# A change to a kernel

A Trainium2 kernel in raw Bass. Each change is traced through the code before it is run; then its result is given, and at the end why.

## The inputs

The reference program's inputs, by name, type and shape:

~~~text
L0_attn_x: float32 [8, 512, 128]
L0_attn_Wq: float32 [128, 128]
L0_attn_Wk: float32 [128, 128]
L0_attn_Wv: float32 [128, 128]
L0_attn_Wbeta: float32 [128, 4]
L0_attn_Wo: float32 [128, 128]
L0_attn_g_norm: float32 [32]
L0_ffn_ln1_g: float32 [128]
L0_ffn_ln1_b: float32 [128]
L0_ffn_ln2_g: float32 [128]
L0_ffn_ln2_b: float32 [128]
L0_ffn_wq: float32 [128, 128]
L0_ffn_bq: float32 [128]
L0_ffn_wk: float32 [128, 128]
L0_ffn_bk: float32 [128]
L0_ffn_wv: float32 [128, 128]
L0_ffn_bv: float32 [128]
L0_ffn_wo: float32 [128, 128]
L0_ffn_bo: float32 [128]
L0_ffn_gate_w: float32 [128, 8]
L0_ffn_gate_b: float32 [8]
L0_ffn_w1: float32 [8, 128, 512]
L0_ffn_b1: float32 [8, 512]
L0_ffn_w2: float32 [8, 512, 128]
L0_ffn_b2: float32 [8, 128]
L1_attn_w_qkv: float32 [128, 3072]
L1_attn_w_out: float32 [1024, 128]
L1_attn_b_out: float32 [128]
L1_attn_ln_gamma: float32 [128]
L1_attn_ln_beta: float32 [128]
L1_ffn_w_freq_real: float32 [128, 128]
L1_ffn_w_freq_imag: float32 [128, 128]
L1_ffn_bias: float32 [128]
~~~

## The kernel

This version passes the check below. Parts that the changes do not touch are left out, as marked.

~~~python
from contextlib import ExitStack
import numpy as np
import concourse.bass as bass
from concourse import mybir
F32 = mybir.dt.float32
F16 = mybir.dt.float16
ALU = mybir.AluOpType
ACT = mybir.ActivationFunctionType
AX = mybir.AxisListType.X
P = 128
B, N, D = 8, 512, 128
NT = N // P
T = B * NT
# ... lines 14 to 23 left out
def wait_ge(eng, sem, value, apart=None):
    eng.wait_ge(sem, value)
    if apart is not None:
        eng.sem_inc(apart, 1)
# ... lines 28 to 30 left out
    def __init__(self, sem, per, credit=0, unit=1):
        self.sem, self.per, self.credit, self.unit = sem, per, credit, unit
    def made(self, it, k):
        return (it * self.per + (k + 1 + self.credit)) * self.unit
# ... lines 35 to 39 left out
        self.eng, self.sem, self.per, self.it, self.n = eng, sem, per, it, 0
    def did(self, ins):
        ins.then_inc(self.sem, 1)
        self.n += 1
    def settle(self, apart=None):
        wait_ge(self.eng, self.sem, self.it * self.per + self.n, apart)
    def close(self):
        assert self.n == self.per, (self.n, self.per)
def bc(ap, n):
    return ap.unsqueeze(len(ap.shape)).broadcast_to([*ap.shape, n])
HA, DA = 4, 32
CH = N // DA
LB = DA // 2
LN_EPS = 1e-5
RMS_EPS = 1e-5
NORM_GROUPS = ((0, 1), (1, 4), (4, B))
def over_chunks(mask):
    return mask[:, :].unsqueeze(1).broadcast_to([P, CH, DA])
def delta_front(nc, g, ins, scratch):
    with ExitStack() as ctx:
        sb = lambda name, shape: ctx.enter_context(nc.sbuf_tensor(name, shape, F32))
        sem = phase_semaphores(nc, ctx, "_a")
        pb = lambda name, *shape: ctx.enter_context(nc.psum_tensor(name + "_ps_a", [P, *shape], F32))
# ... lines 63 to 65 left out
        stats, mv = sb("stats_a", [P, T, 6]), sb("mv_a", [P, T, 2])
        var_eps, rstd, shift = sb("var_eps_a", [P, T]), sb("rstd_a", [P, T]), sb("shift_a", [P, T])
# ... lines 68 to 74 left out
        own, w_loaded, w_ready, built, zeroed = sem("own"), sem("w_a_loaded"), sem("w_ready"), sem("built"), sem("zeroed")
        eye, inv_ready = sem("inv_eye"), [sem(f"inv_ready{i}") for i in range(2)]
        x_loaded = [sem(f"x_loaded{b}") for b in range(B)]
        made = lambda name, per=1: Product(sem(name), per)
        moments, rstd_ready, shift_ready, xn_ready = made("moments"), made("rstd_ready"), made("shift_ready"), made("xn_ready", NT)
# ... lines 80 to 86 left out
        group_of = lambda b: [n for n, (first, end) in enumerate(NORM_GROUPS) if first <= b < end][0]
# ... lines 88 to 166 left out
            def did(ins_):
                ins_.then_inc(own, 1)
                mine[0] += 1
            def settle():
                dve.wait_ge(own, mine[0])
            def take_moments(n):
                first, end = NORM_GROUPS[n]
                for b in range(first, end):
                    dve.wait_ge(x_loaded[b], 16)
                    for k in range(b * NT, (b + 1) * NT):
                        did(dve.bn_stats(stats[:, k, :], g.x[:, k, :]))
                settle()
                for k in range(first * NT, end * NT):
                    did(dve.bn_aggr(mv[:, k, :], stats[:, k, :]))
                settle()
                tiles = slice(first * NT, end * NT)
                dve.tensor_scalar(var_eps[:, tiles], mv[:, tiles, 1], LN_EPS, None, ALU.add).then_inc(moments.sem, 1)
            def centre(n):
                tiles = slice(NORM_GROUPS[n][0] * NT, NORM_GROUPS[n][1] * NT)
                dve.wait_ge(rstd_ready.sem, rstd_ready.made(n, 0))
                dve.scalar_tensor_tensor(out=shift[:, tiles], in0=mv[:, tiles, 0], scalar=-1.0, in1=rstd[:, tiles],
                                         op0=ALU.mult, op1=ALU.mult).then_inc(shift_ready.sem, 1)
# ... lines 189 to 216 left out
            def normalise(b):
                k, q = g.rhs[:, b, :, DA:2 * DA], raw[:, b % 2, 0, :, :]
                dve.wait_ge(inv_norm_ready.sem, inv_norm_ready.made(b, 0))
                dve.tensor_tensor(k, raw[:, b % 2, 1, :, :], bc(inv_norm[:, b % 2, 1, :], DA), ALU.mult).then_inc(normed.sem, 1)
                dve.tensor_tensor(q, q, bc(inv_norm[:, b % 2, 0, :], DA), ALU.mult).then_inc(normed.sem, 1)
                dve.wait_ge(normed.sem, normed.made(b, 0))
                did(dve.transpose(g.kqT[:, b, :, 0, :], k))
                dve.wait_ge(normed.sem, normed.made(b, 1))
                settle()
                dve.transpose(g.kqT[:, b, :, 1, :], q).then_inc(kqT_ready.sem, 1)
# ... lines 227 to 281 left out
            def centre(b):
                act.wait_ge(shift_ready.sem, shift_ready.made(group_of(b), 0))
                if b >= 2:
                    act.wait_ge(xT_ps.sem, xT_ps.made(b - 2, 0))
                for k in range(NT):
                    tile = b * NT + k
                    act.activation(xn[:, b % 2, k, :], g.x[:, tile, :], ACT.Identity, bias=shift[:, tile:tile + 1],
                                   scale=rstd[:, tile:tile + 1]).then_inc(xn_ready.sem, 1)
# ... lines 290 to 384 left out
def delta_solve(nc, g, scratch):
    with ExitStack() as ctx:
        sb = lambda name, shape: ctx.enter_context(nc.sbuf_tensor(name, shape, F32))
        sem = phase_semaphores(nc, ctx, "_s")
        pb = lambda name: ctx.enter_context(nc.psum_tensor(name + "_ps_s", [P, 4, N], F32))
        y_bank, z_bank = pb("y"), pb("z")
        y, z, w = sb("y_s", [P, 2, CH, 2 * DA]), sb("z_s", [P, 2, CH, 2 * DA]), sb("w_s", [P, 2, CH, DA])
        weighted, cross, rhs = sb("weighted", [P, 2, CH, DA]), sb("cross_s", [P, 2, CH, DA]), sb("rhs_s", [P, 2, CH, 2 * DA])
        made = lambda name, per=1: Product(sem(name), per)
# ... lines 394 to 397 left out
        HC = CH // 2
# ... lines 399 to 477 left out
def delta_scan(nc, g):
    with ExitStack() as ctx:
        sb = lambda name, shape: ctx.enter_context(nc.sbuf_tensor(name, shape, F32))
        sem = phase_semaphores(nc, ctx, "_r")
        pb = lambda name: ctx.enter_context(nc.psum_tensor(name + "_ps_r", [P, B, DA], F32))
# ... lines 483 to 485 left out
        made = lambda name, per=1: Product(sem(name), per)
# ... lines 487 to 545 left out
def delta_out(nc, g, ins):
    with ExitStack() as ctx:
        sb = lambda name, shape: ctx.enter_context(nc.sbuf_tensor(name, shape, F32))
        sem = phase_semaphores(nc, ctx, "_o")
        out_bank = [ctx.enter_context(nc.psum_tensor(f"out{i}_ps_o", [P, NT, D], F32)) for i in range(2)]
# ... lines 551 to 553 left out
        w_loaded, wo_ready, own = sem("wo_a_loaded"), sem("wo_a_ready"), sem("own")
        made = lambda name, per=1: Product(sem(name), per)
# ... lines 556 to 580 left out
            def did(ins_):
                ins_.then_inc(own, 1)
                mine[0] += 1
                dve.wait_ge(own, mine[0])
# ... lines 585 to 590 left out
            def normalise(b):
                dve.wait_ge(inv_rms_ready.sem, inv_rms_ready.made(b, 0))
                did(dve.tensor_tensor(on[:, b % 2, :, :], o(b), bc(inv_rms[:, b % 2, :], DA), ALU.mult))
                if b >= 2:
                    dve.wait_ge(out_ps.sem, out_ps.made(b - 2, 0))
                dve.transpose(oT[:, b % 2, :, :], on[:, b % 2, :, :]).then_inc(oT_ready.sem, 1)
# ... lines 597 to 624 left out
        self.scale = float(width) ** -0.5
        assert len(pairs) * width <= SHIFT_ROW and HG * HEAD_ROWS == P and width <= HEAD_ROWS
HG = 4
HEAD_ROWS = P // HG
SHIFT_ROW = 96
RING = 4
EXP_LAG, PV_LAG, OUT_LAG = 2, 3, 4
TILES = HG * NT
L0_ATT = Attention("l0", 16, 8, ((0, 0), (0, 1), (0, 2), (1, 0), (1, 1), (2, 0)))
L1_ATT = Attention("l1", 32, 32, ((0, 0), (0, 1), (1, 0)))
def attention(nc, g, a, scratch, w_out, out, addend):
    W, M, U = a.width, a.total, a.groups
    with ExitStack() as ctx:
        sb = lambda name, shape, dt=F32: ctx.enter_context(nc.sbuf_tensor(f"{name}_{a.name}", shape, dt))
        sem = phase_semaphores(nc, ctx, "_" + a.name)
        pb = lambda name: ctx.enter_context(nc.psum_tensor(f"{name}_{a.name}", [P, N], F32))
        max_ps, exp_ps = [pb(f"max{i}") for i in range(2)], [pb(f"exp{i}") for i in range(3)]
        pv_bank, sums_bank, y_bank = pb("pv_bank"), pb("sums_bank"), pb("y_bank")
# ... lines 643 to 646 left out
        ones = sb("ones", [P, HEAD_ROWS])
        maxima = sb("maxima", [P, 2, NT, HG])
        shift = sb("shift", [TILES, 2, P], F16)
# ... lines 650 to 656 left out
        made = lambda name, per=1: Product(sem(name), per)
        max_tile = made("max_tile", TILES)
        max_taken = made("max_taken", TILES)
        maxT_ps, shift_ready = made("maxT_ps"), made("shift_ready")
# ... lines 661 to 715 left out
        def _(pool):
# ... lines 717 to 719 left out
            pool.affine_select(out=rows, in_=rows, compare_op=ALU.not_equal, fill=1.0, base=0,
                               pattern=[[0, RING], [-1, HG], [0, N]], channel_multiplier=1).then_inc(cleared, 1)
# ... lines 722 to 736 left out
        def _(dve):
# ... lines 738 to 743 left out
            def step(turn, s):
                n = turn * U + s
                for at in range(TILES):
# ... lines 747 to 765 left out
                    if at == TILES - 1 and s == OUT_LAG - 1 and exists(turn, s, OUT_LAG):
                        dve.wait_ge(y_ps.sem, y_ps.made(n - OUT_LAG, 0))
                        tiles = bass.ds((turn - 1) * NT, NT)
# ... lines 769 to 772 left out
        def _(act):
            def step(turn, s):
                n = turn * U + s
                for at in range(TILES):
                    if exists(turn, s, EXP_LAG):
# ... lines 778 to 781 left out
                        act.activation(probs[:, i, at // NT, at % NT, :], exp_ps[exp_bank(s, at)][:, :], ACT.Exp,
                                       scale=a.scale).then_inc(prob_tile.sem, 1)
# ... lines 784 to 791 left out
                    if at == 4 and exists(turn, s, 1):
                        act.wait_ge(maxT_ps.sem, maxT_ps.made(n - 1, 0))
                        act.activation(shift[:, (s - 1) % 2, :], sums_bank[0:TILES, 0:P], ACT.Copy,
                                       scale=-1.0).then_inc(shift_ready.sem, 1)
            stream(act, step)
        @block.tensor
        def _(pe):
            pe.wait_ge(cleared, 2)
            def step(turn, s):
                n = turn * U + s
                for at in range(TILES):
# ... lines 803 to 812 left out
                    if exists(turn, s, EXP_LAG):
# ... lines 814 to 816 left out
                        before = [t for t in range(at) if exp_bank(s, t) == exp_bank(s, at)]
                        if before:
                            pe.wait_ge(prob_tile.sem, prob_tile.made(m, before[-1]))
                        elif exists(turn, s, EXP_LAG + 1):
                            before = [t for t in range(TILES) if exp_bank(s - 1, t) == exp_bank(s, at)]
# ... lines 822 to 877 left out
HALVES = 2
# ... lines 879 to 883 left out
def attention_l0(nc, g, scratch):
    a = L0_ATT
    W, M, U, HH = a.width, a.total, a.groups, HG // HALVES
    assert U == RING and L0_ROWS < PAIR_ROWS and OUT_LAG <= U
    with ExitStack() as ctx:
        sb = lambda name, shape, dt=F32: ctx.enter_context(nc.sbuf_tensor(name + "_l0", shape, dt))
        sem = phase_semaphores(nc, ctx, "_l0")
        pb = lambda name, *shape: ctx.enter_context(nc.psum_tensor(name + "_l0", [P, *shape], F32))
# ... lines 892 to 896 left out
        maxima, shift = sb("maxima", [P, 2, HALVES, NT, HH]), sb("shift", [TILES, 2, P], F16)
# ... lines 898 to 903 left out
        made = lambda name, per=1: Product(sem(name), per)
        max_pair, max_taken = made("max_pair", L0_PAIRS), made("max_taken", L0_PAIRS)
        maxT_ps, shift_ready = made("maxT_ps"), made("shift_ready")
# ... lines 907 to 966 left out
        def _(pool):
            pool.memset(picks[:, :, :], 0.0).then_inc(picks_built, 1)
            pool.wait_ge(picks_built, 1)
            pool.affine_select(out=picks[:, :, :], in_=picks[:, :, :], compare_op=ALU.not_equal, fill=1.0, base=0,
                               pattern=[[-1, HH], [0, N]], channel_multiplier=1).then_inc(picks_built, 1)
        @block.vector
        def _(dve):
            dve.memset(pv_bank[:, :], 0.0).then_inc(cleared, 1)
            def step(turn, s):
                n = turn * U + s
                for p in range(L0_PAIRS):
# ... lines 978 to 991 left out
                    if p == 0 and closes_batch(turn, s, OUT_LAG + 2):
                        dve.wait_ge(y_ps.sem, turn - 1)
                        tiles = bass.ds((turn - 2) * NT, NT)
# ... lines 995 to 998 left out
        def _(act):
            def step(turn, s):
                n = turn * U + s
                for p in range(L0_PAIRS):
                    hh, k = p // NT, p % NT
                    for half in range(HALVES):
                        at = HALVES * p + half
                        if exists(turn, s, EXP_LAG):
# ... lines 1007 to 1010 left out
                            act.activation(probs[:, i, HALVES * hh + half, k, :], exp_ps[half][:, :], ACT.Exp,
                                           scale=a.scale).then_inc(prob_tile.sem, 1)
                        if at == 6 and exists(turn, s, 1):
                            act.wait_ge(maxT_ps.sem, maxT_ps.made(n - 1, 0))
                            act.activation(shift[:, (s - 1) % 2, :], misc[0:TILES, 0:P], ACT.Copy,
                                           scale=-1.0).then_inc(shift_ready.sem, 1)
# ... lines 1017 to 1105 left out
def prep_l0(nc, g, ins, scratch):
    a = L0_ATT
    with ExitStack() as ctx:
        sb = lambda name, shape, dt=F32: ctx.enter_context(nc.sbuf_tensor(name + "_c", shape, dt))
        sem = phase_semaphores(nc, ctx, "_c")
        pb = lambda name: ctx.enter_context(nc.psum_tensor(name + "_ps_c", [P, N], F32))
        znT_bank, qk_bank, v_bank = pb("znT"), [pb("q"), pb("k")], pb("v")
        w = sb("w", [P, 3, D])
        col = sb("col", [P, 4])
        bv = sb("bv", [P, D])
        stats, mv, var_eps, rstd = sb("stats", [P, NT, 6]), sb("mv", [P, NT, 2]), sb("var_eps", [P, 2, NT]), sb("rstd", [P, 2, NT])
        zn, hT = sb("zn", [P, NT, D]), sb("hT", [P, N])
# ... lines 1118 to 1123 left out
        own, own_z, w_loaded = sem("own"), sem("own_z"), sem("w_loaded")
        made = lambda name, per=1, credit=0, unit=1: Product(sem(name), per, credit, unit)
        moments, rstd_ready = made("moments", 2), made("rstd_ready", 2)
        zn_ready, znT_ps, hT_ready = made("zn_ready", NT), made("znT_ps", 1), made("hT_ready", 1)
# ... lines 1128 to 1161 left out
        def _(pool):
            pool.memset(v[:, :, :, :, a.width:L0_V], 1.0).then_inc(ones_built, 1)
            pool.wait_ge(w_loaded, 16 * 9)
            with pool.Fori(0, B) as b:
                for i in range(2):
                    pool.wait_ge(moments.sem, moments.made(b, i))
                    pool.tensor_tensor(rstd[:, i, :], var_eps[:, i, :], g.minus_half[:, 0:NT], ALU.pow).then_inc(rstd_ready.sem, 1)
                for k in range(NT):
                    pool.wait_ge(zn_ready.sem, zn_ready.made(b, k))
# ... lines 1171 to 1173 left out
        def _(dve):
            dve.wait_ge(w_loaded, 16 * 9)
            dve.sem_inc(v_ready.sem, NT)
            def moments_of(rows, me, i):
                for k in range(NT):
                    me.did(dve.bn_stats(stats[:, k, :], rows(k)))
                me.settle(g.passed)
                for k in range(NT):
                    me.did(dve.bn_aggr(mv[:, k, :], stats[:, k, :]))
                me.settle()
                dve.tensor_scalar(var_eps[:, i, :], mv[:, :, 1], LN_EPS, None, ALU.add).then_inc(moments.sem, 1)
# ... lines 1185 to 1187 left out
            def normalise_x(b):
                me = Own(dve, own_z, 3 * NT, b)
                dve.wait_ge(rstd_ready.sem, rstd_ready.made(b, 0))
                for k in range(NT):
                    me.did(dve.tensor_scalar(g.z[:, b * NT + k, :], g.x[:, b * NT + k, :], mv[:, k, 0:1], rstd[:, 0, k:k + 1],
                                             ALU.subtract, ALU.mult))
                me.settle(g.passed)
                moments_of(lambda k: g.z[:, b * NT + k, :], me, 1)
            def normalise_z(b, first=False):
                dve.wait_ge(rstd_ready.sem, rstd_ready.made(b, 1))
                if not first:
                    dve.wait_ge(znT_ps.sem, znT_ps.made(b - 1, 0))
                for k in range(NT):
                    dve.tensor_scalar(zn[:, k, :], g.z[:, b * NT + k, :], mv[:, k, 0:1], rstd[:, 1, k:k + 1],
                                      ALU.subtract, ALU.mult).then_inc(zn_ready.sem, 1)
            def step(b, i, ahead):
                dve.wait_ge(znT_ps.sem, znT_ps.made(b, 0))
                dve.tensor_scalar(hT[:, :], znT_bank[:, :], col[:, 0:1], col[:, 1:2], ALU.mult, ALU.add).then_inc(hT_ready.sem, 1)
                if ahead:
                    normalise_x(b + 1)
                for s in range(2):
                    dve.wait_ge(qk_ps.sem, qk_ps.made(b, s))
                    dve.tensor_scalar(qk[:, s, :], qk_bank[s][:, :], col[:, 2 + s:3 + s], None, ALU.add).then_inc(qk_sb.sem, 1)
# ... lines 1211 to 1219 left out
                dve.tensor_tensor(qk[:, :, :], qk[:, :, :], parts[:, i, :, 0, :], ALU.subtract).then_inc(rest.sem, 1)
# ... lines 1221 to 1223 left out
                dve.tensor_tensor(parts[:, i, :, 2, :], qk[:, :, :], parts[:, i, :, 1, :], ALU.subtract).then_inc(part2.sem, 1)
            moments_of_x(0)
            normalise_x(0)
            normalise_z(0, first=True)
# ... lines 1228 to 1244 left out
        def _(pe):
            pe.wait_ge(w_loaded, 16 * 9)
            def transposes(b):
                for k in range(NT):
                    pe.wait_ge(zn_ready.sem, zn_ready.made(b, k))
                    ins = pe.transpose(znT_bank[:, k * P:(k + 1) * P], zn[:, k, :], g.ident[:, :])
                ins.then_inc(znT_ps.sem, 1)
            def projections(b):
                pe.wait_ge(hT_ready.sem, hT_ready.made(b, 0))
                for s in range(2):
                    pe.matmul(qk_bank[s][:, :], w[:, s, :], hT[:, :], start=True, stop=True).then_inc(qk_ps.sem, 1)
                pe.wait_ge(v_ready.sem, v_ready.made_before(b, NT - 1))
                for k in range(NT):
                    ins = pe.matmul(v_bank[:, k * D:(k + 1) * D], hT[:, k * P:(k + 1) * P], w[:, 2, :], start=True, stop=True)
# ... lines 1259 to 1264 left out
E_, F_ = 8, 512
FT = F_ // P
ROUTES = T + E_
# ... lines 1268 to 1270 left out
def moe(nc, g, ins, scratch):
    I32, U32 = mybir.dt.int32, mybir.dt.uint32
    with ExitStack() as ctx:
        sb = lambda name, shape, dt=F32: ctx.enter_context(nc.sbuf_tensor(name + "_e", shape, dt))
        sem = phase_semaphores(nc, ctx, "_e")
        pb = lambda name: ctx.enter_context(nc.psum_tensor(name + "_ps_e", [P, N], F32))
        zT_bank, mid_bank = [pb(f"zT{i}") for i in range(2)], [pb(f"mid{i}") for i in range(2)]
        midT_bank, y_bank = [pb(f"midT{i}") for i in range(2)], [pb(f"y{i}") for i in range(2)]
        logits_bank, rank_bank = y_bank
        w1, w2 = sb("w1", [P, E_, F_]), sb("w2", [P, E_, FT, D])
        b1, b2 = sb("b1", [P, E_, F_]), sb("b2", [P, E_, D])
        gate_w, gate_b, col = sb("gate_w", [P, E_]), sb("gate_b", [P, E_]), sb("col", [P, 2])
# ... lines 1283 to 1296 stand in the diff
        table, tails = sb("table", [P, 2, ROUTES], I32), sb("tails", [P, E_], I32)
        got = sb("got", [P, SLOTS, ROW])
        oneT, mid = sb("oneT", [P, 2, P]), sb("mid", [P, 2, F_])
        midT, y = sb("midT", [P, 2, FT, P]), sb("y", [P, DEPTH, D])
        back = sb("back", [P, 2, NT, D])
# ... lines 1302 to 1308 stand in the diff
        tail_ready = sem("tail_ready")
        got_in = [sem(f"got_in{s}") for s in range(SLOTS)]
        oneT_ps, oneT_sb, mid_ps, mid_sb = made("oneT_ps"), made("oneT_sb"), made("mid_ps"), made("mid_sb")
        midT_ps, midT_sb, y_ps, y_sb = made("midT_ps"), made("midT_sb"), made("y_ps"), made("y_sb")
        y_out = [sem(f"y_out{s}") for s in range(DEPTH)]
        back_in, added = [sem(f"back_in{s}") for s in range(2)], made("added")
        def fill_tails(eng, experts):
            eng.wait_ge(tail_ready, 1)
# ... lines 1317 to 1322 stand in the diff
            sp.dma_start(gate_w[:, :], ins["L0_ffn_gate_w"]).then_inc(w_loaded, 16)
            sp.dma_start(gate_b[:, :], ins["L0_ffn_gate_b"].partition_broadcast(P)).then_inc(w_loaded, 16)
            for n, name in enumerate(("ln2_g", "ln2_b")):
                sp.dma_start(col[:, n:n + 1], ins["L0_ffn_" + name].rearrange("(p a) -> p a", a=1)).then_inc(w_loaded, 16)
            sp.dma_start(w1[:, :, :], ins["L0_ffn_w1"].rearrange("e p f -> p e f")).then_inc(experts_in, 16)
# ... lines 1328 to 1336 left out
            sp.wait_ge(scattered, 16 * T)
# ... lines 1338 to 1353 left out
        def _(pool):
            pool.iota(rows[:, :, D:ROW].bitcast(I32).rearrange("p k o -> p (k o)"), pattern=[[P, T]], base=0,
                      channel_multiplier=1).then_inc(ids_ready, 1)
            pool.memset(zeros[:, :, :], 0.0).then_inc(zeros_ready, 1)
            pool.wait_ge(zeros_ready, 1)
            pool.iota(zeros[:, :, D:ROW].bitcast(I32).rearrange("p k o -> p (k o)"), pattern=[[P, 2 * E_]], base=B * N,
                      channel_multiplier=1).then_inc(zeros_ready, 1)
            pool.memset(ones[:, :], 1.0).then_inc(built, 1)
            pool.memset(upto[:, :, :], 1.0).then_inc(built, 1)
            pool.wait_ge(built, 2)
            pool.affine_select(out=below[:, :], in_=ones[:, :], compare_op=ALU.is_gt, fill=0.0, base=0, pattern=[[1, P]],
                               channel_multiplier=-1).then_inc(built, 1)
# ... lines 1366 to 1388 stand in the diff
            for i in range(ROUTES):
                pool.wait_ge(y_sb.sem, y_sb.made(i, 0))
                pool.wait_ge(got_in[i % SLOTS], 16 * (i // SLOTS + 1))
                ids = got[:, i % SLOTS, D:ROW].bitcast(U32)
                pool.indirect_dma_start(out=scratch.by_token[:, :], out_offset=bass.IndirectOffsetOnAxis(ids, 0),
                                        in_=y[:, i % DEPTH, :], in_offset=None).then_inc(y_out[i % DEPTH], 16)
        @block.vector
        def _(dve):
            mine = [0]
            def did(ins_):
                ins_.then_inc(own, 1)
# ... lines 1400 to 1429 stand in the diff
                did(dve.tensor_tensor(logits[:, :, :], logits[:, :, :], bc(best[:, :], E_), ALU.is_equal))
                settle()
                did(dve.tensor_tensor(logits[:, :, :], logits[:, :, :], pref[:, :, :], ALU.mult))
# ... lines 1433 to 1460 stand in the diff
                settle()
                did(dve.tensor_reduce(tiles[:, :], over[:, :, :], AX, ALU.add))
                settle()
                did(dve.tensor_tensor(part[:, :, :], tiles[:, :].unsqueeze(1).broadcast_to([P, E_, E_]), upto[:, :, :], ALU.mult))
# ... lines 1465 to 1467 left out
                did(dve.tensor_tensor(past[:, :, :], bc(routes[:, :], E_), ends[:, :].unsqueeze(1).broadcast_to([P, ROUTES, E_]), ALU.is_ge))
# ... lines 1469 to 1471 left out
                did(dve.tensor_tensor(past[:, :, :], past[:, :, :], tiles[:, :].unsqueeze(1).broadcast_to([P, ROUTES, E_]), ALU.mult))
                settle()
                did(dve.tensor_reduce(first[:, :], past[:, :, :], AX, ALU.add))
                settle()
                did(dve.tensor_tensor(first[:, :], routes[:, :], first[:, :], ALU.subtract))
                did(dve.tensor_scalar(table[:, 1, :], owner[:, :], float(E_ - 1), None, ALU.min))
                settle()
                did(dve.tensor_scalar(first[:, :], first[:, :], float(P), None, ALU.mult))
                settle()
                did(dve.scalar_tensor_tensor(out=table[:, 0, :], in0=owner[:, :], scalar=float(REGION), in1=first[:, :],
                                             op0=ALU.mult, op1=ALU.add))
# ... lines 1483 to 1503 stand in the diff
            def lay_out(i):
                dve.wait_ge(oneT_ps.sem, oneT_ps.made(i, 0))
                if i >= 2:
                    dve.wait_ge(mid_ps.sem, mid_ps.made(i - 2, 0))
                dve.tensor_scalar(oneT[:, i % 2, :], zT_bank[i % 2][:, 0:P], col[:, 0:1], col[:, 1:2], ALU.mult,
                                  ALU.add).then_inc(oneT_sb.sem, 1)
            lay_out(0)
            for i in range(ROUTES + 3):
                if i + 1 < ROUTES:
                    lay_out(i + 1)
                if i < ROUTES:
# ... lines 1515 to 1518 left out
                    dve.tensor_tensor(mid[:, i % 2, :].unsqueeze(1), mid_bank[i % 2][:, :].unsqueeze(1), b1[:, bass.ds(expert[i], 1), :],
                                      ALU.add).then_inc(mid_sb.sem, 1)
                if i >= 3:
# ... lines 1522 to 1525 left out
                    dve.tensor_tensor(y[:, n % DEPTH, :].unsqueeze(1), y_bank[n % 2][:, 0:D].unsqueeze(1), b2[:, bass.ds(expert.pop(n), 1), :],
                                      ALU.add).then_inc(y_sb.sem, 1)
            for b in range(B):
                at = slice(b * NT, (b + 1) * NT)
                dve.wait_ge(summed.sem, summed.made(b, 0))
                dve.wait_ge(back_in[b % 2], 16 * (b // 2 + 1))
# ... lines 1532 to 1537 stand in the diff
                act.wait_ge(midT_ps.sem, midT_ps.made(i, 0))
                if i >= 2:
                    act.wait_ge(y_ps.sem, y_ps.made(i - 2, 0))
                act.activation(midT[:, i % 2, :, :].rearrange("p f t -> p (f t)"), midT_bank[i % 2][:, :], ACT.Relu).then_inc(midT_sb.sem, 1)
        @block.tensor
        def _(pe):
            pe.wait_ge(w_loaded, 16 * 4)
            pe.wait_ge(built, 8)
            def transposes(b):
                if b >= 2:
                    pe.wait_ge(hT_ready.sem, hT_ready.made(b - 2, 0))
                for k in range(NT):
                    pe.wait_ge(zn_ready.sem, zn_ready.made(b, k))
                    last = pe.transpose(zT_bank[b % 2][:, k * P:(k + 1) * P], rows[:, b * NT + k, 0:D], g.ident[:, :])
# ... lines 1552 to 1577 stand in the diff
                pe.wait_ge(got_in[i % SLOTS], 16 * (i // SLOTS + 1))
                if i >= 2:
                    pe.wait_ge(oneT_sb.sem, oneT_sb.made(i - 2, 0))
                pe.transpose(zT_bank[i % 2][:, 0:P], got[:, i % SLOTS, 0:D], g.ident[:, :]).then_inc(oneT_ps.sem, 1)
            expert = {}
            def first_product(i):
# ... lines 1584 to 1586 left out
                pe.matmul(mid_bank[i % 2][:, :].unsqueeze(1), oneT[:, i % 2, :], w1[:, bass.ds(expert[i], 1), :], start=True,
# ... lines 1588 to 1592 left out
            def mid_transposes(i):
# ... lines 1594 to 1596 left out
                for f in range(FT):
                    last = pe.transpose(midT_bank[i % 2][:, f * P:(f + 1) * P], mid[:, i % 2, f * P:(f + 1) * P], g.ident[:, :])
                last.then_inc(midT_ps.sem, 1)
            def second_product(i):
# ... lines 1601 to 1604 left out
                for f in range(FT):
                    last = pe.matmul(y_bank[i % 2][:, 0:D].unsqueeze(1), midT[:, i % 2, f, :], w2[:, bass.ds(e, 1), f, :],
                                     start=(f == 0), stop=(f == FT - 1))
                last.then_inc(y_ps.sem, 1)
# ... lines 1609 to 1622 left out
def prep_l1(nc, g, ins, scratch):
    a = L1_ATT
    with ExitStack() as ctx:
        sb = lambda name, shape, dt=F32: ctx.enter_context(nc.sbuf_tensor(name + "_g", shape, dt))
        sem = phase_semaphores(nc, ctx, "_g")
        pb = lambda name: ctx.enter_context(nc.psum_tensor(name + "_ps_g", [P, N], F32))
        xnT_bank, bank = pb("xnT"), [pb(f"ring{i}") for i in range(4)]
        w = sb("w", [P, 3 * a.heads * a.width])
        stats, mv, var_eps, rstd = sb("stats", [P, NT, 6]), sb("mv", [P, NT, 2]), sb("var_eps", [P, NT]), sb("rstd", [P, NT])
# ... lines 1632 to 1635 left out
        own, w_loaded, out_loaded = sem("own"), sem("w_loaded"), sem("out_loaded")
        made = lambda name, per=1, credit=0, unit=1: Product(sem(name), per, credit, unit)
        moments, rstd_ready, zn_ready = made("moments"), made("rstd_ready"), made("xn_ready", NT, NT)
# ... lines 1639 to 1645 left out
        def _(sp):
            sp.dma_start(w[:, :], ins["L1_attn_w_qkv"]).then_inc(w_loaded, 16)
# ... lines 1648 to 1668 left out
        def _(pool):
            with pool.Fori(0, B) as b:
                pool.wait_ge(moments.sem, moments.made(b, 0))
                pool.tensor_tensor(rstd[:, :], var_eps[:, :], g.minus_half[:, 0:NT], ALU.pow).then_inc(rstd_ready.sem, 1)
        @block.vector
        def _(dve):
            dve.sem_inc(part1.sem, QK_TILES)
            def normalise(b, it):
                me = Own(dve, own, 2 * NT, it)
                for k in range(NT):
                    me.did(dve.bn_stats(stats[:, k, :], g.x[:, b * NT + k, :]))
                me.settle(g.passed)
                for k in range(NT):
                    me.did(dve.bn_aggr(mv[:, k, :], stats[:, k, :]))
                me.settle()
                dve.tensor_scalar(var_eps[:, :], mv[:, :, 1], LN_EPS, None, ALU.add).then_inc(moments.sem, 1)
                dve.wait_ge(rstd_ready.sem, rstd_ready.made(it, 0))
                dve.wait_ge(xnT_ps.sem, xnT_ps.made_before(it, 0))
                for k in range(NT):
                    dve.tensor_scalar(xn[:, k, :], g.x[:, b * NT + k, :], mv[:, k, 0:1], rstd[:, k:k + 1],
                                      ALU.subtract, ALU.mult).then_inc(zn_ready.sem, 1)
            with dve.Fori(0, B) as b:
                normalise(b, b)
                for i in range(QK_TILES):
                    dve.wait_ge(part0.sem, part0.made(b, i))
                    dve.tensor_tensor(parts[:, i, 1, :], bank[i % 4][:, :], parts[:, i, 0, :], ALU.subtract).then_inc(part1.sem, 1)
        @block.scalar
        def _(act):
            act.sem_inc(v_sb.sem, v_cols)
            with act.Fori(0, B) as b:
                act.wait_ge(xnT_ps.sem, xnT_ps.made(b, 0))
                act.copy(xnT[:, 0, :], xnT_bank[:, :]).then_inc(xnT_sb.sem, 1)
                for i in range(QK_TILES):
                    act.wait_ge(tile_ps.sem, tile_ps.made(b, i))
                    act.wait_ge(parts_stored[i].sem, parts_stored[i].made_before(b, 0))
                    act.copy(parts[:, i, 0, :], bank[i % 4][:, :]).then_inc(part0.sem, 1)
# ... lines 1705 to 1737 left out
def post_l1(nc, g, ins, out):
    with ExitStack() as ctx:
        sb = lambda name, shape, dt=F32: ctx.enter_context(nc.sbuf_tensor(name + "_h", shape, dt))
        sem = phase_semaphores(nc, ctx, "_h")
        pb = lambda name: ctx.enter_context(nc.psum_tensor(name + "_ps_h", [P, N], F32))
        xnT_bank, f_bank, filter_bank = [pb(f"xnT{s}") for s in range(2)], [pb(f"f{s}") for s in range(2)], pb("filter")
        rows = sb("rows", [P, 3, D])
        fourier, wf, filt, half = sb("fourier", [P, 3, D]), sb("wf", [P, 2, D]), sb("filter", [P, D]), sb("half", [P, 2, D])
        stats, mv = sb("stats", [P, 2, 2, NT, 6]), sb("mv", [P, 2, 2, NT, 2])
        var_eps, rstd, shift = sb("var_eps", [P, 2, 2, NT]), sb("rstd", [P, 2, 2, NT]), sb("shift", [P, 2, 2, NT])
        xn, xnT, res = sb("xn", [P, 2, NT, D]), sb("xnT", [P, 2, N]), sb("res", [P, 2, NT, D])
        own, rows_loaded, w_loaded = sem("own"), sem("rows_loaded"), sem("w_loaded")
        half_ps, half_sb, filt_ps, filt_sb = sem("half_ps"), sem("half_sb"), sem("filt_ps"), sem("filt_sb")
        made = lambda name, per=1: Product(sem(name), per)
        moments, rstd_ready, shift_ready = [[made(f"{n}{i}") for i in range(2)] for n in ("moments", "rstd_ready", "shift_ready")]
# ... lines 1753 to 1773 left out
        def _(pool):
            def reciprocal_std(i, b):
                pool.wait_ge(moments[i].sem, moments[i].made(b, 0))
                pool.tensor_tensor(rstd[:, i, b % 2, :], var_eps[:, i, b % 2, :], g.minus_half[:, 0:NT], ALU.pow).then_inc(rstd_ready[i].sem, 1)
# ... lines 1778 to 1793 left out
        def _(dve):
            mine = [0]
            def did(ins_):
                ins_.then_inc(own, 1)
                mine[0] += 1
            def settle():
                dve.wait_ge(own, mine[0])
# ... lines 1801 to 1808 left out
            def centre(i, b):
                dve.wait_ge(rstd_ready[i].sem, rstd_ready[i].made(b, 0))
                dve.scalar_tensor_tensor(out=shift[:, i, b % 2, :], in0=mv[:, i, b % 2, :, 0], scalar=-1.0, in1=rstd[:, i, b % 2, :],
                                         op0=ALU.mult, op1=ALU.mult).then_inc(shift_ready[i].sem, 1)
# ... lines 1813 to 1844 left out
        def _(act):
            def scaled(i, b, k):
                return dict(bias=shift[:, i, b % 2, k:k + 1], scale=rstd[:, i, b % 2, k:k + 1])
            for t in range(1, B + 3):
                if t <= B:
                    b = t - 1
                    act.wait_ge(shift_ready[0].sem, shift_ready[0].made(b, 0))
                    for k in range(NT):
                        last = act.activation(g.y[:, b * NT + k, :], g.y[:, b * NT + k, :], ACT.Identity, **scaled(0, b, k))
# ... lines 1854 to 1866 left out
        def _(pe):
# ... lines 1868 to 1877 left out
            for b in range(B):
                if b >= 2:
                    pe.wait_ge(xnT_sb.sem, xnT_sb.made(b - 2, 0))
                for k in range(NT):
                    pe.wait_ge(xn_ready.sem, xn_ready.made(b, k))
                    last = pe.transpose(xnT_bank[b % 2][:, k * P:(k + 1) * P], xn[:, b % 2, k, :], g.ident[:, :])
# ... lines 1884 to 1887 left out
                for k in range(NT):
                    last = pe.matmul(f_bank[b % 2][:, k * D:(k + 1) * D], xnT[:, b % 2, k * P:(k + 1) * P], filt[:, :], start=True, stop=True)
# ... lines 1890 to 1893 left out
        sb = lambda name, shape: ctx.enter_context(nc.sbuf_tensor(name, shape, F32))
# ... lines 1895 to 1897 left out
        g.minus_half = sb("minus_half", [P, 64])
# ... lines 1899 to 1956 left out
~~~

## The check

Each version is built for the chip and then run in the instruction-level simulator with its race detector on. The run must end, and the outputs must be finite and agree with the reference within bounds. A version can fail by a data race, a semaphore race, a deadlock, NaN or inf, wrong values, a read of memory that it has not written, or a refusal by the build. The simulator fills memory that was never written with NaN and refuses most reads of bytes that still belong to an earlier tile. The race detector takes semaphore waits and drains, with what follows from them, as order. Queue order serves between TensorE's matmuls and transposes, except in the row-tile case below; on another engine it does not order a compute instruction's write after an earlier compute instruction's read, whatever the distance. It also counts as data races, when nothing orders them, two engines on one PSUM bank and 32-partition quadrant, reads included; two matmuls from different row tiles of one tiling mode into one bank and quadrant; and two Pool instructions in which different Q7 cores both read or both write the same 16 partitions, the cores being counted from each operand's start partition. A wait on an engine's compute instruction covers its earlier compute instructions. Most reads of SBUF or PSUM bytes last written under another tensor's name are refused, padding included.

## Change 1, to the kernel above

~~~diff
--- before.py
+++ after.py
@@ -1283,14 +1283,14 @@
         rows = sb("rows", [P, T, ROW])
         zeros = sb("zeros", [P, 2 * E_, ROW])
         below, ones = sb("below", [P, P]), sb("ones", [P, P])
-        pref, region, upto = sb("pref", [P, NT, E_]), sb("region", [P, E_]), sb("upto", [P, E_, E_])
+        pref, region, upto = sb("pref", [P, 2 * NT, E_]), sb("region", [P, E_]), sb("upto", [P, E_, E_])
         steps, routes = sb("steps", [P, T]), sb("routes", [P, ROUTES])
-        stats, mv = sb("stats", [P, 2, NT, 6]), sb("mv", [P, 2, NT, 2])
-        var_eps, rstd = sb("var_eps", [P, 2, NT]), sb("rstd", [P, 2, NT])
+        stats, mv = sb("stats", [P, T, 6]), sb("mv", [P, T, 2])
+        var_eps, rstd, shift = sb("var_eps", [P, T]), sb("rstd", [P, T]), sb("shift", [P, T])
         hT = sb("hT", [P, 2, N])
-        logits, best = sb("logits", [P, NT, E_]), sb("best", [P, NT])
+        logits, best = sb("logits", [P, 2 * NT, E_]), sb("best", [P, 2 * NT])
         choice, before = sb("choice", [P, T, E_]), sb("before", [P, T + 1, E_])
-        place, placed, dest = sb("place", [P, NT, E_]), sb("placed", [P, NT]), sb("dest", [P, T], U32)
+        place, placed, dest = sb("place", [P, 2 * NT, E_]), sb("placed", [P, 2 * NT]), sb("dest", [P, T], U32)
         count, tiles, ends = sb("count", [P, E_]), sb("tiles", [P, E_]), sb("ends", [P, E_])
         over, part = sb("over", [P, E_, T]), sb("part", [P, E_, E_])
         past, owner, first = sb("past", [P, ROUTES, E_]), sb("owner", [P, ROUTES]), sb("first", [P, ROUTES])
@@ -1302,7 +1302,7 @@
         own, w_loaded, experts_in, zeroed = sem("own"), sem("w_loaded"), sem("experts_in"), sem("zeroed")
         built, ids_ready, zeros_ready = sem("built"), sem("ids_ready"), sem("zeros_ready")
         made = lambda name, per=1: Product(sem(name), per)
-        moments, rstd_ready, zn_ready = made("moments"), made("rstd_ready"), made("zn_ready", NT)
+        moments, rstd_ready, shift_ready, zn_ready = made("moments"), made("rstd_ready"), made("shift_ready"), made("zn_ready", NT)
         zT_ps, hT_ready, logits_ps, chosen = made("zT_ps"), made("hT_ready"), made("logits_ps"), made("chosen")
         rank_ps, dest_ready, summed = made("rank_ps"), made("dest_ready"), made("summed")
         counted, table_ready, scattered = sem("counted"), sem("table_ready"), sem("scattered")
@@ -1317,6 +1317,11 @@
             for e in experts:
                 at = eng.value_load(tails[0:1, e:e + 1], min_val=e * REGION, max_val=e * REGION + B * N)
                 eng.dma_start(scratch.sorted[bass.ds(at, P), :], zeros[:, e, :]).then_inc(zeroed, 16)
+        group_of = lambda b: [n for n, (first, end) in enumerate(NORM_GROUPS) if first <= b < end][0]
+        tiles_of = lambda n: slice(NORM_GROUPS[n][0] * NT, NORM_GROUPS[n][1] * NT)
+        PAIRS = B // 2
+        of_pair = lambda p: slice(p * 2 * NT, (p + 1) * 2 * NT)
+        in_bank = lambda p: slice(p * 2 * NT * E_, (p + 1) * 2 * NT * E_)
         block = ctx.enter_context(nc.Block())
         @block.sync
         def _(sp):
@@ -1366,23 +1371,21 @@
             pool.affine_select(out=upto[:, :, :], in_=upto[:, :, :], compare_op=ALU.is_ge, fill=0.0, base=0,
                                pattern=[[1, E_], [-1, E_]], channel_multiplier=0).then_inc(built, 1)
             exact = dict(allow_small_or_imprecise_dtypes=True, channel_multiplier=0)
-            pool.iota(pref[:, :, :], pattern=[[0, NT], [-1, E_]], base=E_, **exact).then_inc(built, 1)
+            pool.iota(pref[:, :, :], pattern=[[0, 2 * NT], [-1, E_]], base=E_, **exact).then_inc(built, 1)
             pool.iota(region[:, :], pattern=[[REGION, E_]], base=0, **exact).then_inc(built, 1)
             pool.iota(steps[:, :], pattern=[[P, T]], base=0, **exact).then_inc(built, 1)
             pool.iota(routes[:, :], pattern=[[1, ROUTES]], base=0, **exact).then_inc(built, 1)
-            def reciprocal_std(b):
-                pool.wait_ge(moments.sem, moments.made(b, 0))
-                pool.tensor_tensor(rstd[:, b % 2, :], var_eps[:, b % 2, :], g.minus_half[:, 0:NT], ALU.pow).then_inc(rstd_ready.sem, 1)
-            def scatter(b):
-                pool.wait_ge(dest_ready.sem, dest_ready.made(b, 0))
-                for k in range(b * NT, (b + 1) * NT):
+            def scatter(p):
+                pool.wait_ge(dest_ready.sem, dest_ready.made(p, 0))
+                for k in range(of_pair(p).start, of_pair(p).stop):
                     pool.indirect_dma_start(out=scratch.sorted[:, :], out_offset=bass.IndirectOffsetOnAxis(dest[:, k:k + 1], 0),
                                             in_=rows[:, k, :], in_offset=None).then_inc(scattered, 16)
-            for i in range(B + 2):
-                if i < B:
-                    reciprocal_std(i)
-                if i >= 2:
-                    scatter(i - 2)
+            for n in range(len(NORM_GROUPS)):
+                pool.wait_ge(moments.sem, moments.made(n, 0))
+                size = tiles_of(n).stop - tiles_of(n).start
+                pool.tensor_tensor(rstd[:, tiles_of(n)], var_eps[:, tiles_of(n)], g.minus_half[:, 0:size], ALU.pow).then_inc(rstd_ready.sem, 1)
+            for p in range(PAIRS):
+                scatter(p)
             for b in range(B):
                 pool.tensor_tensor(g.x[:, b * NT:(b + 1) * NT, :], g.x[:, b * NT:(b + 1) * NT, :], g.z[:, b * NT:(b + 1) * NT, :],
                                    ALU.add).then_inc(summed.sem, 1)
@@ -1400,30 +1403,24 @@
                 mine[0] += 1
             def settle():
                 dve.wait_ge(own, mine[0])
-            z = lambda b, k: g.z[:, b * NT + k, :]
-            def take_moments(b):
-                if b >= 2:
-                    dve.wait_ge(rstd_ready.sem, rstd_ready.made(b - 2, 0))
-                for k in range(NT):
-                    did(dve.bn_stats(stats[:, b % 2, k, :], z(b, k)))
-                settle()
-                for k in range(NT):
-                    did(dve.bn_aggr(mv[:, b % 2, k, :], stats[:, b % 2, k, :]))
-                settle()
-                dve.tensor_scalar(var_eps[:, b % 2, :], mv[:, b % 2, :, 1], LN_EPS, None, ALU.add).then_inc(moments.sem, 1)
-            def normalise(b):
-                dve.wait_ge(rstd_ready.sem, rstd_ready.made(b, 0))
-                for k in range(NT):
-                    dve.tensor_scalar(rows[:, b * NT + k, 0:D], z(b, k), mv[:, b % 2, k, 0:1], rstd[:, b % 2, k:k + 1],
-                                      ALU.subtract, ALU.mult).then_inc(zn_ready.sem, 1)
-            def affine(b):
-                dve.wait_ge(zT_ps.sem, zT_ps.made(b, 0))
-                dve.tensor_scalar(hT[:, b % 2, :], zT_bank[b % 2][:, :], col[:, 0:1], col[:, 1:2], ALU.mult, ALU.add).then_inc(hT_ready.sem, 1)
-            def choose(b):
-                at = slice(b * NT, (b + 1) * NT)
-                dve.wait_ge(logits_ps.sem, logits_ps.made(b, 0))
-                did(dve.tensor_tensor(logits[:, :, :], logits_bank[:, 0:NT * E_].rearrange("p (k e) -> p k e", k=NT),
-                                      gate_b[:, :].unsqueeze(1).broadcast_to([P, NT, E_]), ALU.add))
+            def take_moments(n):
+                tiles = tiles_of(n)
+                for k in range(tiles.start, tiles.stop):
+                    did(dve.bn_stats(stats[:, k, :], g.z[:, k, :]))
+                settle()
+                for k in range(tiles.start, tiles.stop):
+                    did(dve.bn_aggr(mv[:, k, :], stats[:, k, :]))
+                settle()
+                dve.tensor_scalar(var_eps[:, tiles], mv[:, tiles, 1], LN_EPS, None, ALU.add).then_inc(moments.sem, 1)
+            def centre(n):
+                tiles = tiles_of(n)
+                dve.wait_ge(rstd_ready.sem, rstd_ready.made(n, 0))
+                dve.scalar_tensor_tensor(out=shift[:, tiles], in0=mv[:, tiles, 0], scalar=-1.0, in1=rstd[:, tiles],
+                                         op0=ALU.mult, op1=ALU.mult).then_inc(shift_ready.sem, 1)
+            def choose(p):
+                dve.wait_ge(logits_ps.sem, logits_ps.made(2 * p + 1, 0))
+                did(dve.tensor_tensor(logits[:, :, :], logits_bank[:, in_bank(p)].rearrange("p (k e) -> p k e", e=E_),
+                                      gate_b[:, :].unsqueeze(1).broadcast_to([P, 2 * NT, E_]), ALU.add))
                 settle()
                 did(dve.tensor_reduce(best[:, :], logits[:, :, :], AX, ALU.max))
                 settle()
@@ -1433,28 +1430,27 @@
                 settle()
                 did(dve.tensor_reduce(best[:, :], logits[:, :, :], AX, ALU.max))
                 settle()
-                did(dve.tensor_tensor(choice[:, at, :], logits[:, :, :], bc(best[:, :], E_), ALU.is_equal))
-                settle()
-                for k in range(b * NT, (b + 1) * NT):
+                did(dve.tensor_tensor(choice[:, of_pair(p), :], logits[:, :, :], bc(best[:, :], E_), ALU.is_equal))
+                settle()
+                for k in range(of_pair(p).start, of_pair(p).stop):
                     last = dve.tensor_tensor(before[:, k + 1, :], before[:, k, :], choice[:, k, :], ALU.add)
-                    if k + 1 < (b + 1) * NT:
+                    if k + 1 < of_pair(p).stop:
                         did(last)
                         settle()
                 last.then_inc(chosen.sem, 1)
-            def destine(b):
-                at = slice(b * NT, (b + 1) * NT)
-                dve.wait_ge(rank_ps.sem, rank_ps.made(b, 0))
-                did(dve.tensor_tensor(place[:, :, :], rank_bank[:, 0:NT * E_].rearrange("p (k e) -> p k e", k=NT),
-                                      region[:, :].unsqueeze(1).broadcast_to([P, NT, E_]), ALU.add))
-                settle()
-                did(dve.tensor_tensor(place[:, :, :], place[:, :, :], choice[:, at, :], ALU.mult))
+            def destine(p):
+                dve.wait_ge(rank_ps.sem, rank_ps.made(p, 0))
+                did(dve.tensor_tensor(place[:, :, :], rank_bank[:, in_bank(p)].rearrange("p (k e) -> p k e", e=E_),
+                                      region[:, :].unsqueeze(1).broadcast_to([P, 2 * NT, E_]), ALU.add))
+                settle()
+                did(dve.tensor_tensor(place[:, :, :], place[:, :, :], choice[:, of_pair(p), :], ALU.mult))
                 settle()
                 did(dve.tensor_reduce(placed[:, :], place[:, :, :], AX, ALU.add))
                 settle()
-                dve.tensor_copy(dest[:, at], placed[:, :]).then_inc(dest_ready.sem, 1)
+                dve.tensor_copy(dest[:, of_pair(p)], placed[:, :]).then_inc(dest_ready.sem, 1)
             def tabulate():
                 dve.wait_ge(counted, 1)
-                did(dve.tensor_copy(count[:, :], logits_bank[:, 0:E_]))
+                did(dve.tensor_copy(count[:, :], logits_bank[:, T * E_:(T + 1) * E_]))
                 settle()
                 dve.tensor_tensor(tails[:, :], count[:, :], region[:, :], ALU.add).then_inc(tail_ready, 1)
                 did(dve.tensor_tensor(over[:, :, :], bc(count[:, :], T), steps[:, :].unsqueeze(1).broadcast_to([P, E_, T]), ALU.is_gt))
@@ -1483,21 +1479,17 @@
                 settle()
                 dve.sem_inc(table_ready, 1)
             did(dve.memset(before[:, 0, :], 0.0))
+            take_moments(0)
+            take_moments(1)
+            centre(0)
+            take_moments(2)
+            centre(1)
+            centre(2)
             dve.wait_ge(w_loaded, 16 * 4)
             dve.wait_ge(built, 8)
-            dve.wait_ge(ids_ready, 1)
-            settle()
-            for i in range(B + 2):
-                if i < B:
-                    take_moments(i)
-                if 1 <= i <= B:
-                    affine(i - 1)
-                if i >= 2:
-                    destine(i - 2)
-                if i < B:
-                    normalise(i)
-                if 1 <= i <= B:
-                    choose(i - 1)
+            for p in range(PAIRS):
+                choose(p)
+                destine(p)
             tabulate()
             dve.wait_ge(experts_in, 64)
             expert = {}
@@ -1532,6 +1524,23 @@
                 dve.tensor_tensor(g.x[:, at, :], g.x[:, at, :], back[:, b % 2, :, :], ALU.add).then_inc(added.sem, 1)
         @block.scalar
         def _(act):
+            def normalise(b):
+                act.wait_ge(shift_ready.sem, shift_ready.made(group_of(b), 0))
+                for k in range(b * NT, (b + 1) * NT):
+                    act.activation(rows[:, k, 0:D], g.z[:, k, :], ACT.Identity, bias=shift[:, k:k + 1],
+                                   scale=rstd[:, k:k + 1]).then_inc(zn_ready.sem, 1)
+            def affine(b):
+                act.wait_ge(zT_ps.sem, zT_ps.made(b, 0))
+                if b >= 2:
+                    act.wait_ge(logits_ps.sem, logits_ps.made(b - 2, 0))
+                act.activation(hT[:, b % 2, :], zT_bank[b % 2][:, :], ACT.Identity, bias=col[:, 1:2], scale=col[:, 0:1]).then_inc(hT_ready.sem, 1)
+            act.wait_ge(ids_ready, 1)
+            act.wait_ge(w_loaded, 16 * 4)
+            normalise(0)
+            for b in range(B):
+                if b + 1 < B:
+                    normalise(b + 1)
+                affine(b)
             act.wait_ge(zeros_ready, 2)
             fill_tails(act, range(E_ // 2, E_))
             for i in range(ROUTES):
@@ -1552,26 +1561,23 @@
                 last.then_inc(zT_ps.sem, 1)
             def score(b):
                 pe.wait_ge(hT_ready.sem, hT_ready.made(b, 0))
-                if b:
-                    pe.wait_ge(chosen.sem, chosen.made(b - 1, 0))
-                for k in range(NT):
-                    last = pe.matmul(logits_bank[:, k * E_:(k + 1) * E_], hT[:, b % 2, k * P:(k + 1) * P], gate_w[:, :], start=True, stop=True)
+                for k in range(NT):
+                    at = (b * NT + k) * E_
+                    last = pe.matmul(logits_bank[:, at:at + E_], hT[:, b % 2, k * P:(k + 1) * P], gate_w[:, :], start=True, stop=True)
                 last.then_inc(logits_ps.sem, 1)
-            def rank(b):
-                at = slice(b * NT, (b + 1) * NT)
-                pe.wait_ge(chosen.sem, chosen.made(b, 0))
-                if b:
-                    pe.wait_ge(dest_ready.sem, dest_ready.made(b - 1, 0))
-                pe.matmul(rank_bank[:, 0:NT * E_], below[:, :], choice[:, at, :], start=True, stop=False)
-                pe.matmul(rank_bank[:, 0:NT * E_], ones[:, :], before[:, at, :], start=False, stop=True).then_inc(rank_ps.sem, 1)
-            for i in range(B + 1):
-                if i >= 1:
-                    score(i - 1)
-                if i < B:
-                    transposes(i)
-                if i >= 1:
-                    rank(i - 1)
-            pe.matmul(logits_bank[:, 0:E_], ones[:, :], before[:, T, :], start=True, stop=True).then_inc(counted, 1)
+            def rank(p):
+                pe.wait_ge(chosen.sem, chosen.made(p, 0))
+                pe.matmul(rank_bank[:, in_bank(p)], below[:, :], choice[:, of_pair(p), :], start=True, stop=False)
+                pe.matmul(rank_bank[:, in_bank(p)], ones[:, :], before[:, of_pair(p), :], start=False, stop=True).then_inc(rank_ps.sem, 1)
+            transposes(0)
+            for b in range(B):
+                if b + 1 < B:
+                    transposes(b + 1)
+                score(b)
+                if b >= 2 and b % 2 == 0:
+                    rank(b // 2 - 1)
+            rank(PAIRS - 1)
+            pe.matmul(logits_bank[:, T * E_:(T + 1) * E_], ones[:, :], before[:, T, :], start=True, stop=True).then_inc(counted, 1)
             pe.wait_ge(experts_in, 64)
             pe.wait_ge(table_ready, 1)
             def one_transpose(i):
~~~

### Trace

1. The hunks in order.
- 1283: `pref`, `logits`, `best`, `place`, `placed` grow from NT to 2*NT tiles; `stats`, `mv`, `var_eps`, `rstd` are indexed by all T = 32 tiles; `shift` [P, 32] is new.
- 1302: new semaphore `shift_ready`.
- 1317: helpers. `tiles_of` gives 0:4, 4:16, 16:32; `of_pair(p)` is 8p:8p+8; `in_bank(p)` is columns 64p:64p+64.
- 1366: Pool fills `pref` for 8 tiles, computes `rstd` per group, scatters per pair.
- 1400: DVE `take_moments` works per group, `centre` is new, `normalise` and `affine` leave DVE, `choose` works per pair.
- 1433: `choose`, `destine` per pair; `count` is read from `logits_bank` columns 256:264.
- 1483: new DVE order; the `ids_ready` wait and one `settle()` go.
- 1532: ScalarE takes `normalise` (writes `rows`) and `affine` (reads `zT_bank`, writes `hT`).
- 1552: `score` writes its own columns of `logits_bank` and loses the `chosen` wait; `rank` writes `in_bank(p)` and loses the `dest_ready` wait; new PE order.

2. Shapes and bounds. `logits_bank` and `rank_bank` are `[P, N]` fp32, 512 columns, 2 KiB: one bank each. `score` writes `at = (b*4+k)*8`, from 0:8 (b=0, k=0) to 248:256 (b=7, k=3); the count goes to 256:264. `rank(3)` writes 192:256, and its moving operand `choice[:, 24:32, :]` holds 64 columns. `g.minus_half[:, 0:size]` has size 4, 12, 16 within 64. `choose(p)` reads the columns of batches 2p and 2p+1 and waits for `logits_ps` at 2p+2, so every column read has been written. No PSUM tensor is added; SBUF grows by about 1 KiB per partition.

3. The moments chain. Is any statistic read before its writer ends? `settle()` stands between `bn_stats`, `bn_aggr` and the `var_eps` write, which raises `moments` to 1, 2, 3. Pool waits `moments.made(n, 0)` = n+1 and writes `rstd[:, tiles_of(n)]`; `centre(n)` waits `rstd_ready` n+1. Groups use disjoint slices, so the removed `rstd_ready.made(b - 2, 0)` wait has no reuse left to guard. ScalarE `normalise(b)` waits `shift_ready` 1 for b=0, 2 for b=1..3, 3 for b=4..7; that `centre` followed the `rstd_ready` wait, so `rstd` is ordered too. The value is z*rstd − mean*rstd, the same normalisation. The memset of `before[:, 0, :]` is covered by the first `settle()` in `take_moments(0)`.

4. ScalarE's new operands. `bias` and `scale` are `[P, 1]` fp32 SBUF pointers, which ACTIVATE takes, and the input of `affine` is fp32 PSUM. `act.wait_ge(ids_ready, 1)` and `act.wait_ge(w_loaded, 16 * 4)` order the iota on `rows` and the load of `col`. Reuse of `hT[:, b % 2]`: `affine(2)` waits `logits_ps` 1, the end of `score(0)`, which read slot 0. Reuse of `zT_bank[b % 2]`: `transposes(2)` waits `hT_ready` 1, the end of `affine(0)`. `affine(1)` reads bank 1 while `transposes(2)` writes bank 0, a different bank. The scatter of pair p reads `rows` after `dest_ready` p+1, which follows `logits_ps` 2p+2, `hT_ready`, `zT_ps` and `zn_ready` of both batches.

5. Is there a cycle? PE runs T0, T1, S0, T2, S1, T3, S2, R0, T4, S3, T5, S4, R1, …, T7, S6, R2, S7, R3, count. ScalarE runs N0, N1, A0, N2, A1, N3, A2, N4, …. R0 needs `chosen` 1, which needs `logits_ps` 2 from S1, earlier on PE. `destine(0)` needs `rank_ps` 1 from R0. `choose(1)` needs S3, after R0 and needing A3, which needs T3, `logits_ps` 2 and N4 (`shift_ready` 3, from the DVE prologue). Pool does its three `pow` instructions before any scatter. R3 needs `choose(3)`, which needs S7 and `destine(2)` after R2. Every wait can be met; `scattered` still totals 16*32.

6. `logits_bank`, writer against reader. `choose(0)` does `dve.wait_ge(logits_ps.sem, logits_ps.made(2 * p + 1, 0))`, value 2, then reads columns 0:64 on all 128 partitions. `score(2)` writes columns 64:96 of the same bank on all 128 partitions (`hT` slice of 128 columns as stationary). What orders `score(2)` against that read? Its only wait is `pe.wait_ge(hT_ready.sem, hT_ready.made(b, 0))`, value 3, from `affine(2)`, which waited `zT_ps` 3 and `logits_ps` 1. T3 just before it waits `hT_ready` 2 and `zn_ready` 13..16. ScalarE's knowledge of DVE ends at `centre`, before `choose(0)`. The first PE wait on `chosen` is in `rank(0)`, issued after `score(2)` by `score(b)` then `if b >= 2 and b % 2 == 0: rank(b // 2 - 1)`. In the other direction, `logits_ps` 2 covers S1 and earlier, not S2. The removed `pe.wait_ge(chosen.sem, chosen.made(b - 1, 0))` was this order.

7. Do disjoint columns save it? The Trainium skill, page "PSUM — Partial Sum Buffer", states that two engines on one bank and quadrant collide even at different addresses, and that the guard goes by bank and quadrant. The check counts such a pair as a data race. The same gap recurs: `choose(1)` (`logits_ps` 4) against `score(4)`, since PE has then waited only `chosen` 1; `choose(2)` against `score(6)`. `score(3)` is behind `chosen` 1 and is ordered after `choose(0)`'s read.

8. `rank_bank`. `destine(0)` reads columns 0:64 after `rank_ps` 1. `rank(1)` writes 64:128 after `chosen` 2, raised by `choose(1)`, which DVE issues after `destine(0)`; a wait on an engine's compute instruction covers its earlier compute instructions. The same holds for `rank(3)` through `chosen` 4 after `destine(2)`. This removal is closed by `pe.wait_ge(chosen.sem, chosen.made(p, 0))`. Each start/stop pair finishes before the next `start=True` in that bank, so the cleared bits cost no sum.

9. The count matmul follows `rank(3)`'s wait on `chosen` 4, which covers the last read of `logits_bank` and the write of `before[:, 32, :]`; `tabulate` reads after `counted` 1.

10. DVE neighbours. `choose(1)` reads `before[:, 8, :]`, written by `last` of `choose(0)` with `chosen`; `destine(0)`'s `rank_ps` wait follows PE's `chosen` wait, which orders it. `destine(0)`'s copy reads `placed`; `destine(1)` rewrites it after many `settle()` calls on later DVE instructions. `best` and `logits` are settled inside `choose`.

11. Weighing. Shapes, operands, the moments chain, `hT`, `zT_bank`, `rank_bank` and the wait graph close. One fault stands: `score(2)` on TensorE and the first read of `choose(0)` on VectorE touch `logits_bank` in all four quadrants with no semaphore path either way, a gap in the order that exists on every schedule and comes before any later use of the routing. The forecast is a data race reported as a PSUM bank conflict on `logits_bank`.

Verdict before the run: it fails with a data race (chance of passing: 3 in 100).

### Result

The version failed with a data race.

~~~text
PsumBankConflict: PSUM bank conflict (core 0): PE WRITE(y0_ps_e) and the earlier DVE READ(y0_ps_e) both use PSUM bank 6, partitions 0-31, and nothing orders them: the earlier instruction is DVE instruction #1029 and engine PE is only synchronized with DVE instructions through #1027.
Prior Instruction I-7864 : DVE TensorTensor wait:S[logits_ps_e]>=2 out=[dt.float32@logits_e_set:[[64, 128], [1, 64]]] in=[dt.float32@y0_ps_e_set:[[512, 128], [1, 64]], dt.float32@gate_b_e_set:[[8, 128], [0, 8], [1, 8]]] op=AluOpType.add  update:S[own_e]++1
Current Instruction I-9543 :  PE Matmult wait:S[hT_ready_e]>=3 out=[dt.float32@y0_ps_e_set+64:[[512, 128], [1, 8]]] in=[dt.float32@gate_w_e_set:[[8, 128], [1, 8]], dt.float32@hT_e_set:[[1024, 128], [1, 128]]] start_tensor_calc=True stop_tensor_calc=True tile_size=(128, 128) tile_position=(0, 0) 
~~~

## Trying a fix

Step 6 found this: DVE #1029, with `logits_ps_e` >= 2, is `choose(0)`'s read of `y0_ps_e`; the matmul at +64, with `hT_ready_e` >= 3, is `score(2)`. Step 7's recurrences need the same cure: each even `score` from 2 must wait for the preceding pair's `chosen`.

~~~diff
--- before.py
+++ after.py
@@ -1561,4 +1561,6 @@
                 last.then_inc(zT_ps.sem, 1)
             def score(b):
+                if b >= 2 and b % 2 == 0:
+                    pe.wait_ge(chosen.sem, chosen.made(b // 2 - 1, 0))
                 pe.wait_ge(hT_ready.sem, hT_ready.made(b, 0))
                 for k in range(NT):
~~~

The wait puts `score(2)`, `score(4)` and `score(6)` after `choose(0)`, `choose(1)` and `choose(2)`; each odd score follows its even one. No cycle appears: `choose(p)` needs `score(2 * p + 1)` and earlier ranks, all issued before the wait, and `chosen` keeps its counts. `rank_bank`, `hT` and `zT_bank` keep their guards. What remains is a hidden fault in a left-out line, or a near-tied route turned by the new rounding of ScalarE's normalisation. Chance of passing: 88 in 100.

The patched version passed the check.

The run confirms that the three added waits clear the reported conflict and that the waits can all be met; it was not run on a chip. The patch cures the fault and keeps pairs, own columns and ScalarE's work. It gives up the overlap of `score(2)`, `score(4)` and `score(6)` with the rest of `choose`, since `chosen` comes at its end, not after the bank read. No further place shows.

## Why change 1 failed

The message and the Trainium skill, page "PSUM — Partial Sum Buffer", give the deciding rule: on one bank and quadrant, disjoint columns do not separate two engines. Before the change, each `score` after the first waited for the previous batch's `chosen`.

On a chip the fault would matter when the accesses overlap: the same page reports `PSUM_COLLISION` and wrong data for colliding readers (not run on a chip).

The trace in hindsight. Steps 6 and 7 decided it, and they hold. One figure is wrong: step 2 says that SBUF grows by about 1 KiB per partition, but the changed shapes add 1,504 bytes, about 1.5 KiB, which does not touch the verdict. The recurrences in step 7 follow from the code but were not reported; the patched version orders them too. It leaves `rank_bank` and the moments chain as the change wrote them, so its pass bears out steps 3 and 8, and step 5's claim that every wait can be met, which rested in part on unprinted sync-queue lines.

To carry over. When a change drops a wait because writer and reader now use different columns of one PSUM tensor, check whether those columns share a bank and quadrant. If they do, find an order made by semaphore waits or drains, one way or the other, between every two accesses to that bank and quadrant from different engines, reads included, and follow each engine's instructions in issue order.
